# A change to a kernel

A Trainium2 kernel in raw Bass. Each change is traced through the code before it is run; then its result is given, and at the end why.

## The inputs

From the reference program:

~~~python
kernel_name = 'mk_gnn_ffn_d2_gnn_r8_3aae04'
~~~

The reference program's inputs, by name, type and shape:

~~~text
x: float32 [2500, 256]
src: int32 [40000]
dst: int32 [40000]
edge_type_8: int32 [40000]
L0_gnn_W1: float32 [8, 256, 256]
L0_gnn_self_w1: float32 [256, 256]
L0_gnn_b1: float32 [256]
L0_gnn_W2: float32 [8, 256, 256]
L0_gnn_self_w2: float32 [256, 256]
L0_gnn_b2: float32 [256]
L0_ffn_Wg: float32 [8, 256]
L0_ffn_bg: float32 [8]
L0_ffn_W1: float32 [8, 1024, 256]
L0_ffn_b1: float32 [8, 1024]
L0_ffn_W2: float32 [8, 256, 1024]
L0_ffn_b2: float32 [8, 256]
L1_gnn_W1: float32 [256, 256]
L1_gnn_b1: float32 [256]
L1_gnn_W2: float32 [256, 256]
L1_gnn_b2: float32 [256]
L1_gnn_W3: float32 [256, 128]
L1_gnn_b3: float32 [128]
L1_gnn_Wp: float32 [128, 256]
L1_gnn_bp: float32 [256]
L1_ffn_Wr: float32 [256, 8]
L1_ffn_br: float32 [8]
L1_ffn_ln_g: float32 [8, 256]
L1_ffn_ln_b: float32 [8, 256]
L1_ffn_W1: float32 [8, 256, 1024]
L1_ffn_b1: float32 [8, 1024]
L1_ffn_W2: float32 [8, 1024, 256]
L1_ffn_b2: float32 [8, 256]
~~~

## The kernel

This version passes the check below. Parts that the changes do not touch are left out, as marked.

~~~python
from collections import namedtuple
from contextlib import ExitStack, contextmanager
import concourse.bass as bass
from concourse import mybir
F32 = mybir.dt.float32
U32 = mybir.dt.uint32
F16 = mybir.dt.float16
F32R = mybir.dt.float32r
I32 = mybir.dt.int32
ALU = mybir.AluOpType
ACT = mybir.ActivationFunctionType
AX = mybir.AxisListType
# ... lines 13 to 15 left out
KD = D // P
TILES = -(-NODES // P)
# ... lines 18 to 20 left out
ETILES = -(-EDGES // P)
# ... lines 22 to 29 left out
RINGROWS = 32
# ... lines 31 to 42 left out
WINDOW = 6
# ... lines 44 to 46 left out
COUNTWORK = WINDOW * P + KEYS // 2 + NPAD
LOADS = 4
XROWS = 4
STRIPS = 3
NODEW = (0, KD * D, 2 * KD * D, 2 * KD * D + KD * D // 2, 2 * KD * D + KD * D // 2 + D)
ACCW = D + 1
E = 8
H = 1024
# ... lines 55 to 57 left out
MTILES = (NPAD * TOPK + E * (P - 1)) // P
SLOTS = MTILES * P
W1E = KD * H
UNITW = KD * H
W2E = HC * D
WE = W1E + W2E
RING = E // 2
# ... lines 65 to 71 stand in the diff
BIASW = H + D
ROWS = NPAD + P
EPS = 1e-5
NEG = -3.0e38
RELW = KD * (REL + 1) * D
# ... lines 77 to 83 left out
class Chain:
    def __init__(self, eng, sem, base=0):
        self.eng, self.sem, self.base, self.n = eng, sem, base, 0
    def __call__(self, ins):
        ins.then_inc(self.sem, 1)
        self.n += 1
        self.eng.wait_ge(self.sem, self.base + self.n)
class Count:
    def __init__(self, sem):
        self.sem, self.base = sem, 0
def build(nc, a, out):
    with ExitStack() as ctx:
        Program(nc, a, out, ctx).run()
class Program:
    def __init__(self, nc, a, out, ctx):
        self.nc, self.a, self.out = nc, a, out
        def sb(name, shape, dt=F32):
            return ctx.enter_context(nc.sbuf_tensor(name, shape, dt))
# ... lines 102 to 104 left out
        self.wgate = sb("w_gate", [P, KD * E])
# ... lines 106 to 126 left out
        self.texp = sb("tile_expert", [1, MTILES + E], I32)
        self.window = sb("window", [1, NARROWS], I32)
        self.uncounted = sb("uncounted", [1, 1], I32)
        self.column = sb("column", [P, 4])
        self.iota_e = sb("iota_e", [P, TILES * E])
        self.ps = [ctx.enter_context(nc.psum_tensor(f"ps{b}", [P, 512], F32)) for b in range(8)]
        self.gate = ctx.enter_context(nc.semaphore("gate"))
# ... lines 134 to 139 stand in the diff
        self.sets = [[ctx.enter_context(nc.semaphore(f"set{k}_{n}")) for n in range(SET)] for k in range(2)]
        self.turn = 0
        self.scopes = 0
        self.pace = lambda: None
# ... lines 144 to 152 left out
        self.split_weights = dram("split_weights", [(UNITS + LATE) // 2, P, 2 * WE])
# ... lines 154 to 163 left out
    def scoped(self, ctx, name, cols):
        self.scopes += 1
        return ctx.enter_context(self.nc.sbuf_tensor(f"{name}_{self.scopes}", [P, cols], F32))
    @contextmanager
    def relational_memory(self):
        with ExitStack() as ctx:
            halves = self.scoped(ctx, "relation_halves", 2 * RELW + 4 * D)
# ... lines 171 to 173 left out
            rest = self.scoped(ctx, "relation_rest", RING * 2 * WE - 2 * RELW - 4 * D)
            self.stage = [rest[:, s * REL * D:(s + 1) * REL * D] for s in range(2)]
            self.rows = rest[:, 0:RINGROWS * ACCW]
            self.raw = rest[:, RINGROWS * ACCW:RINGROWS * ACCW + RELW]
            self.rest = rest[:, RINGROWS * ACCW + RELW:]
            self.units = [rest[:, 2 * REL * D:2 * REL * D + 2 * UNITW], self.rest[:, 0:2 * UNITW]]
            self.late_unit = [self.rest[:, k * UNITW:(k + 1) * UNITW] for k in range(2)]
            self.next_stage = [self.rest[:, 2 * UNITW + s * REL * D:2 * UNITW + (s + 1) * REL * D] for s in range(2)]
            yield
    @contextmanager
    def ring_memory(self):
        with ExitStack() as ctx:
            self.big = self.scoped(ctx, "ring", RING * 2 * WE)
            self.rows = self.big[:, 0:RINGROWS * D]
            self.count_work = self.big[:, RINGROWS * D:RINGROWS * D + COUNTWORK]
            self.late_unit = [self.big[:, RINGROWS * D + COUNTWORK + k * UNITW:RINGROWS * D + COUNTWORK + (k + 1) * UNITW] for k in range(2)]
            at = RINGROWS * D + COUNTWORK + 2 * UNITW
            self.first_logits = self.big[:, at:at + TILES * E]
            yield
    @contextmanager
    def count_memory(self):
        with ExitStack() as ctx:
            f32r = lambda name, cols: self.scoped(ctx, name, cols)[:, :].bitcast(F32R)
            strip = self.scoped(ctx, "strip", NPAD // 2)
            self.strips = [s.bitcast(F16) for s in (self.slots[:, 0:NPAD // 2], self.slots[:, NPAD // 2:NPAD], strip[:, :])]
            self.node_raw = self.slots[:, 0:NODEW[-1]]
            self.ident_high = f32r("ident_high", P)
            self.blocks = [f32r("blocks", NPAD) for _ in range(2)]
            self.node_split = [f32r("node_weights", NODEW[-1]) for _ in range(2)]
            turned = f32r("turned", 4 * D)
# ... lines 204 to 209 stand in the diff
        with ExitStack() as ctx:
            self.scratch = self.scoped(ctx, "scratch", SCRATCH)
            self.stats = self.scratch[:, 0:TILES * 6]
            self.row_stats = self.scratch[:, SCRATCH - TILES * 6:SCRATCH]
            slots = self.slots = self.scoped(ctx, "slots", SLOTCOLS)
            self.onehots = slots[:, 0:HOTROWS * GROUP * P]
            sc = self.scratch
# ... lines 217 to 223 left out
    def run(self):
# ... lines 225 to 239 left out
        with self.working(), self.count_memory():
            self.statistics(second=True)
            self.transform(self.prep_norm, self.node_groups(0), self.tab_node, halves=True, keep=True)
            for layer in range(3):
                self.node_layer(layer)
# ... lines 245 to 248 left out
    def mixture(self, m):
        self.statistics(fetch=lambda eng: self.first_split(eng, m))
        self.transform(self.prep_norm, self.gate_groups(m), self.tab_node, kept=True, fetch=self.store_x(self.out))
        self.route(m)
    def constants(self):
        nc = self.nc
        with self.stage_block() as (block, sem):
            masked = sem("masked")
            @block.gpsimd
            def _(pool):
                nc.gpsimd.memset(self.x[:, (TILES - 1) * D:TILES * D], 0.0)
                nc.gpsimd.memset(self.acc[:, :].rearrange("p (t w) -> p t w", w=ACCW)[:, :, D:ACCW], 0.0)
                nc.gpsimd.iota(self.iota_e[:, :], [[0, TILES], [1, E]], base=-E, channel_multiplier=0,
                               allow_small_or_imprecise_dtypes=True)
                nc.gpsimd.memset(self.ident[:, :], 0.0).then_inc(masked, 1)
                nc.gpsimd.memset(self.tri[:, :], 1.0).then_inc(masked, 1)
# ... lines 265 to 267 left out
                pool.wait_ge(masked, 2)
# ... lines 269 to 272 left out
    def fetch_x(self, sp, loaded):
        x = self.a["x"]
        xv = self.x[:, 0:(TILES - 1) * D].rearrange("p (t d) -> p t d", d=D)
        sp.dma_start(xv, x[0:(TILES - 1) * P, :].rearrange("(t p) d -> p t d", p=P)).then_inc(loaded, 16)
        sp.dma_start(self.x[0:LAST, (TILES - 1) * D:TILES * D], x[(TILES - 1) * P:NODES, :]).then_inc(loaded, 16)
# ... lines 278 to 284 left out
    def both(self, *fetches):
        return lambda sp, loaded: sum(f(sp, loaded) for f in fetches)
    def edge_layout(self, fetch):
        nc, a = self.nc, self.a
        W = ECH * P
        with ExitStack() as ctx:
            names = ("dst", "src", "edge_type_8")
            big = self.rest
            at = [big[:, k * W:(k + 1) * W].bitcast(I32) for k in range(5)]
            raw, whole, part = at[0:3], at[3], at[4]
# ... lines 295 to 301 left out
            sc = self.scratch
# ... lines 303 to 313 left out
            block, sem = ctx.enter_context(self.stage_block())
            (fetched, variance, rooted, x_loaded, padded, loaded, link, numbered, compared, bounded, counted, based, spread_ready, spread,
             keys_ready, turned, chosen, placed, ranked, done) = sem(
                "fetched", "variance", "rooted", "x_loaded", "padded", "loaded", "link", "numbered", "compared", "bounded", "counted", "based",
                "spread_ready", "spread", "keys_ready", "turned", "chosen", "placed", "ranked", "done")
            @block.gpsimd
            def _(pool):
                for r, fill in zip(raw, (NPAD - 1, 0, 0)):
                    nc.gpsimd.memset(r[:, (ECH - 1) * P:ECH * P], fill).then_inc(padded, 1)
                nc.gpsimd.iota(number, [[P, ECH]], base=1, channel_multiplier=1, allow_small_or_imprecise_dtypes=True).then_inc(numbered, 1)
# ... lines 324 to 327 left out
            def _(sp):
                sp.wait_ge(padded, 3)
                for r, name in zip(raw, names):
                    full = a[name][0:EFULL * P].rearrange("(t e) -> t e", e=P)
                    for c in range(ECH):
                        k = min(P, EFULL - c * P)
                        sp.dma_start(r[0:k, c * P:(c + 1) * P], full[c * P:c * P + k, :]).then_inc(loaded, 16)
                    k = EFULL - (ECH - 1) * P
                    sp.dma_start(r[k:k + 1, (ECH - 1) * P:(ECH - 1) * P + EREST],
                                 a[name][EFULL * P:EDGES].rearrange("(t e) -> t e", t=1)).then_inc(loaded, 16)
# ... lines 338 to 340 left out
            def _(dve):
                step = Chain(dve, link)
                v = nc.vector
                dve.wait_ge(loaded, 16 * 3 * (ECH + 1))
# ... lines 345 to 381 left out
                dve.wait_ge(numbered, 1)
# ... lines 383 to 398 left out
                dve.wait_ge(spread, 1)
# ... lines 400 to 406 left out
                v.tensor_reduce(batch_col, tmp[:, 0:ECH * GROUPS].rearrange("p (c g) -> p c g", c=ECH), AX.X, ALU.add).then_inc(ranked, 1)
# ... lines 408 to 435 left out
            def _(pe):
# ... lines 437 to 456 left out
                t.matmul(ps[4][0:1, 0:PLACES + 1], self.ones[0:TILES, 0:1], rows3[0:TILES, :], start=True, stop=True).then_inc(spread, 1)
# ... lines 458 to 462 left out
                pe.wait_ge(ranked, 1)
# ... lines 464 to 471 left out
    def small(self, to, of, rows=KD, bias=None, bias_to=None):
        def fetch(sp, loaded):
            sp.dma_start(to.rearrange("p (k o) -> p k o", k=rows), of.rearrange("(k p) o -> p k o", p=P)).then_inc(loaded, 16)
            if bias is not None:
                row = self.bias[:, 0:bias.shape[0]] if bias_to is None else bias_to
                sp.dma_start(row, self.spread(bias)).then_inc(loaded, 16)
            return 1 + (bias is not None)
        return fetch
    def relational(self, of, self_of, bias=None):
        to, own = self.raw[:, 0:KD * REL * D], self.raw[:, KD * REL * D:RELW]
        to, of = to.rearrange("p (k r o) -> p k r o", k=KD, r=REL), of.rearrange("r (k p) o -> p k r o", p=P)
        def fetch(sp, loaded):
            for k in range(KD):
                self.pace()
                sp.dma_start(to[:, k], of[:, k]).then_inc(loaded, 16)
# ... lines 487 to 491 left out
    def spread(self, row):
        return row.rearrange("(a n) -> a n", a=1).to_broadcast([P, row.shape[0]])
    def statistics(self, second=False, fetch=None):
        nc = self.nc
        x3 = self.x[:, :].rearrange("p (t d) -> p t d", d=D)
        with self.stage_block() as (block, sem):
            link, variance, rooted, first_in, fetched, node_high = sem("link", "variance", "rooted", "first_in", "fetched", "node_high")
# ... lines 499 to 501 left out
            def _(sp):
# ... lines 503 to 506 left out
                a, raw = self.a, self.node_raw
# ... lines 508 to 541 left out
            def _(act):
                if second:
                    act.wait_ge(first_in, 16)
                    nc.scalar.activation(self.node_split[0][:, 0:NODEW[1]], self.node_raw[:, 0:NODEW[1]], ACT.Copy).then_inc(node_high, 1)
                self.root(act, variance, rooted)
                if second:
                    act.wait_ge(fetched, 16 * 9)
                    nc.scalar.activation(self.node_split[0][:, NODEW[1]:], self.node_raw[:, NODEW[1]:], ACT.Copy).then_inc(node_high, 1)
# ... lines 550 to 586 left out
    def load_strip(self, sp, layer, b):
        n = (layer * TILES + b) % STRIPS
        return sp.dma_start(self.strips[n], self.tab_counts[b % TILES]).then_inc(self.strip_in[n], 16)
    def strip_of(self, eng, layer, b):
        n = layer * TILES + b
        eng.wait_ge(self.strip_in[n % STRIPS], 16 * (n // STRIPS + 1))
# ... lines 593 to 646 left out
    def transformation(self, sem, prep, groups, table, relu=False, chunks=KD, halves=False, kept=False, fetch=None, keep=False, split=None, x_bias=None):
# ... lines 648 to 659 left out
        if splits:
            unit_in, unit_stored = ([sem(f"{n}{s}") for s in range(2)] for n in ("unit_in", "unit_stored"))
            unit_high, unit_low, part_high, part_low = sem("unit_high", "unit_low", "part_high", "part_low")
            raw, half = ([self.units[k][:, u * UNITW:(u + 1) * UNITW] for u in range(2)] for k in range(2))
# ... lines 664 to 666 left out
        def vector(dve):
# ... lines 668 to 672 left out
            def take(i):
# ... lines 674 to 677 left out
                if halves:
# ... lines 679 to 684 left out
                    if relu:
                        v.scalar_tensor_tensor(out=low, in0=p, scalar=0.0, in1=high, op0=ALU.max, op1=ALU.subtract).then_inc(hT_ready, 1)
                    else:
                        v.tensor_tensor(low, p, high, ALU.subtract).then_inc(hT_ready, 1)
# ... lines 689 to 692 left out
            def low_part(g):
                dve.wait_ge(part_high, g + 1)
                v.tensor_tensor(part(self.relw[1], g).bitcast(F32R), part(self.raw, g), part(self.relw[0], g).bitcast(F32R),
                                ALU.subtract).then_inc(part_low, 1)
# ... lines 697 to 699 left out
            for i in range(TILES):
# ... lines 701 to 706 left out
                if splits and i % 2 == 0 and 2 <= i < 2 * per_split + 2:
                    u = i // 2 - 1
                    dve.wait_ge(unit_high, u + 1)
                    v.tensor_tensor(raw[u % 2].bitcast(F32R), raw[u % 2], half[u % 2].bitcast(F32R), ALU.subtract).then_inc(unit_low, 1)
# ... lines 711 to 745 left out
        def scalar(act):
            def load_unit(u):
                act.dma_start(raw[u % 2], self.a["ffn_units"][split * per_split + u]).then_inc(unit_in[u % 2], 16)
            def store_unit(u):
                s, w = u % 2, split * per_split + u
                act.wait_ge(unit_low, u + 1)
                to = self.split_weights[w // 2].rearrange("p (h w c) -> p h w c", h=2, w=2)[:, :, w % 2, :]
                act.dma_start(to[:, 0, :], half[s]).then_inc(unit_stored[s], 16)
                act.dma_start(to[:, 1, :], raw[s]).then_inc(unit_stored[s], 16)
            def unit_step(i):
                u = i // 2
                if i % 2 == 1:
                    if 0 <= u - 1 < per_split:
                        store_unit(u - 1)
                    if u < per_split:
                        act.wait_ge(unit_in[u % 2], 16 * (u // 2 + 1))
                        nc.scalar.activation(half[u % 2].bitcast(F32R), raw[u % 2], ACT.Copy).then_inc(unit_high, 1)
# ... lines 763 to 765 left out
            if splits:
                for u in range(2):
                    load_unit(u)
                for g in range(ng):
                    nc.scalar.activation(part(self.relw[0], g).bitcast(F32R), part(self.raw, g), ACT.Copy).then_inc(part_high, 1)
            for i in range(TILES):
                if kept:
                    act.wait_ge(rows_ready, i + 1)
                    nc.scalar.activation(self.acc_tile(i), self.hn[i % 2][:, :], ACT.Copy).then_inc(rows_kept, 1)
# ... lines 775 to 787 left out
        def sync(sp):
# ... lines 789 to 791 left out
            if keep:
                for b in range(STRIPS):
                    self.load_strip(sp, 0, b)
                for n in range(STRIPS):
# ... lines 796 to 822 left out
    def aggregate_and_transform(self):
# ... lines 824 to 830 left out
        with self.stage_block() as (block, sem):
            onehot_ready, landed, consumed, summed, added, ones_set = sem(
                "onehot_ready", "landed", "consumed", "summed", "added", "ones_set")
            squared = sem("squared")
            unit_in, unit_high, unit_low, unit_stored, part_high, part_low = sem(
                "unit_in", "unit_high", "unit_low", "unit_stored", "part_high", "part_low")
            rows_ready, turned, high_ready, hT_ready, bank_full, staged = sem(
                "rows_ready", "turned", "high_ready", "hT_ready", "bank_full", "staged")
# ... lines 839 to 845 stand in the diff
                g.base += 16 * sum(t // GROUP % RINGBATCHES == s for t in range(ETILES))
            steps = STEPS * TILES
            def complete(b):
                return min(STEPS * (b + 1) + SLACK - 1, GROUPS - 1)
            def bank(n, w):
# ... lines 851 to 867 left out
            def _(act):
                def load_unit(u):
                    if u:
                        act.wait_ge(unit_stored, 32 * u)
                    act.dma_start(raw, self.a["ffn_units"][units[u]]).then_inc(unit_in, 16)
                def unit_to_high(u):
                    act.wait_ge(unit_in, 16 * (u + 1))
                    nc.scalar.activation(high.bitcast(F32R), raw, ACT.Copy).then_inc(unit_high, 1)
                def store_unit(u):
                    w = units[u]
                    act.wait_ge(unit_low, u + 1)
                    to = self.split_weights[w // 2].rearrange("p (h w c) -> p h w c", h=2, w=2)[:, :, w % 2, :]
                    act.dma_start(to[:, 0, :], high).then_inc(unit_stored, 16)
                    act.dma_start(to[:, 1, :], raw).then_inc(unit_stored, 16)
                def put(n):
# ... lines 883 to 889 left out
                    nc.scalar.activation(self.next_stage[s][:, (k - 1) * 512:k * 512], bank(n, 512), ACT.Copy).then_inc(bank_free[n % OUTBANKS], 1)
# ... lines 891 to 910 left out
                for g in range(STEPS):
                    nc.scalar.activation(part(self.relw[0], g).bitcast(F32R), part(self.raw, g), ACT.Copy).then_inc(part_high, 1)
                for g in range(steps + lag):
# ... lines 914 to 917 left out
                    u = g // UNITSTEP
                    if u < len(units):
                        if g % UNITSTEP == UNITSTEP // 2:
                            unit_to_high(u)
                        if g % UNITSTEP == UNITSTEP // 2 + 1:
                            store_unit(u)
                        if g % UNITSTEP == UNITSTEP - 1 and u + 1 < len(units):
                            load_unit(u + 1)
                act.wait_ge(unit_stored, 32 * len(units))
# ... lines 927 to 937 left out
            def _(dve):
                v = nc.vector
                def add(g):
                    at = dve.value_load(self.bucket[0:1, g:g + 1], min_val=0, max_val=(TILES - 1) * ACCW)
                    to = self.acc[:, bass.ds(at, wide)]
# ... lines 943 to 952 left out
                def take(b):
# ... lines 954 to 959 left out
                    v.scalar_tensor_tensor(out=low, in0=psT[:, 0:D], scalar=0.0, in1=high, op0=ALU.max, op1=ALU.subtract).then_inc(hT_ready, 1)
# ... lines 961 to 964 left out
                def low_part(g):
                    dve.wait_ge(part_high, g + 1)
                    v.tensor_tensor(part(self.relw[1], g).bitcast(F32R), part(self.raw, g), part(self.relw[0], g).bitcast(F32R),
                                    ALU.subtract).then_inc(part_low, 1)
                def unit_to_low(u):
                    dve.wait_ge(unit_high, u + 1)
                    v.tensor_tensor(raw.bitcast(F32R), raw, high.bitcast(F32R), ALU.subtract).then_inc(unit_low, 1)
# ... lines 972 to 1062 left out
    def aggregate_and_gate(self):
# ... lines 1064 to 1066 left out
        with self.stage_block() as (block, sem):
            onehot_ready, landed, consumed, summed, added, emptied, unit_high, unit_low = sem(
                "onehot_ready", "landed", "consumed", "summed", "added", "emptied", "unit_high", "unit_low")
            link, degree, rooted, squared = sem("link", "degree", "rooted", "squared")
# ... lines 1071 to 1076 left out
            raw, high = self.late_unit
# ... lines 1078 to 1085 left out
            first_unit, units = UNITS, LATE // 2
# ... lines 1087 to 1122 left out
            def _(act):
                def load_unit(u):
                    act.dma_start(raw, self.a["ffn_units"][first_unit + u]).then_inc(unit_in, 16)
                def unit_to_high(u):
                    act.wait_ge(unit_in, 16 * (u + 1))
                    nc.scalar.activation(high.bitcast(F32R), raw, ACT.Copy).then_inc(unit_high, 1)
                def store_unit(u):
# ... lines 1130 to 1133 left out
                    act.dma_start(to[:, 1, :], raw).then_inc(unit_stored, 16)
                def take_counts(k):
# ... lines 1136 to 1139 left out
                    for g in range(2):
                        to = strips[b % 2][:, g * (NPAD // 2):(g + 1) * (NPAD // 2)].rearrange("p (g c) -> p g c", c=P)
                        nc.scalar.activation(to[:, :, q * NARROW:(q + 1) * NARROW],
                                             self.ps[BANKS + k % 2 * 2 + g][:, 0:half].rearrange("p (g c) -> p g c", c=NARROW),
                                             ACT.Copy).then_inc(bank_out, 1)
# ... lines 1145 to 1168 left out
                def take_turned(b):
# ... lines 1170 to 1172 left out
                    nc.scalar.activation(self.hT[b % 2][:, :], psT[:, 0:D], ACT.Copy).then_inc(hT_ready, 1)
                def take_logits(b):
                    act.wait_ge(logits_full, b + 1)
                    nc.scalar.activation(self.first_logits[:, b * E:(b + 1) * E], psG[:, 0:E], ACT.Copy).then_inc(logits_out, 1)
# ... lines 1177 to 1198 left out
                act.wait_ge(unit_stored, 32 * units)
# ... lines 1200 to 1213 left out
            def _(dve):
                v = nc.vector
                step = Chain(dve, link)
                def add(g):
                    at = dve.value_load(self.bucket[0:1, g:g + 1], min_val=0, max_val=(TILES - 1) * ACCW)
# ... lines 1219 to 1223 left out
                def unit_to_low(u):
                    dve.wait_ge(unit_high, u + 1)
                    v.tensor_tensor(raw.bitcast(F32R), raw, high.bitcast(F32R), ALU.subtract).then_inc(unit_low, 1)
                def count_hots(k):
                    at = dve.value_load(self.window[0:1, k:k + 1], min_val=0, max_val=ETILES - WINDOW)
# ... lines 1229 to 1330 left out
    def gate_again(self):
        nc = self.nc
        x3 = self.x[:, :].rearrange("p (t d) -> p t d", d=D)
        with self.stage_block() as (block, sem):
            again = self.transformation(sem, self.prep_norm, self.gate_groups(0), self.tab_node, kept=True, fetch=self.store_x(self.xsum))
            x_loaded, link, variance, rooted = sem("x_loaded", "link", "variance", "rooted")
# ... lines 1337 to 1353 left out
            def _(dve):
                with self.when(dve, False):
                    v = nc.vector
                    step = Chain(dve, link)
# ... lines 1358 to 1368 left out
    def gathering(self, sem, table, width):
# ... lines 1370 to 1372 left out
        gathered, before = [g.sem for g in self.regathered], [g.base for g in self.regathered]
# ... lines 1374 to 1394 left out
        def vector(dve):
# ... lines 1396 to 1405 left out
            for g in range(GROUPS):
                if g + HOTROWS - 1 < GROUPS:
                    onehots(g + HOTROWS - 1)
                at = dve.value_load(self.bucket[0:1, g:g + 1], min_val=0, max_val=(TILES - 1) * ACCW)
                to = self.acc[:, bass.ds(at, width)]
# ... lines 1411 to 1429 left out
    def node_layer(self, layer):
        nc = self.nc
        width = self.node_width(layer)
        final = layer == 2
        wide = D if final else self.node_width(layer + 1)
        chunks = width // P
        weights = self.node_weights(layer + 1)
        groups = self.project_groups() if final else self.node_groups(layer + 1)
        psD, psT, psM = self.ps[0:2], self.ps[2:4], self.ps[4:6]
        half = NPAD // 2
        begin, end = (2 if layer else 0), (TILES if final else TILES + 2)
        bias = [self.bias_turned[:, 2 * layer + k:2 * layer + k + 1] for k in range(chunks)]
        x3 = self.x[:, :].rearrange("p (t d) -> p t d", d=D)
        with self.stage_block() as (block, sem):
# ... lines 1444 to 1464 stand in the diff
                    gather.gpsimd(pool)
            @block.scalar
            def _(act):
                def block_first(b):
                    strip = self.strip_of(act, layer, b)
                    if b >= 2:
                        act.wait_ge(dense_full, b - 1)
                    nc.scalar.activation(self.blocks[b % 2][:, 0:half], strip[:, 0:half], ACT.Copy).then_inc(blocks_first, 1)
# ... lines 1473 to 1478 left out
                def turned_high(b):
# ... lines 1480 to 1482 left out
                    nc.scalar.activation(self.row_halves[b % 2][0][:, 0:width], self.hT[b % 2][:, 0:width], ACT.Copy).then_inc(high_ready, 1)
                def next_high(b):
                    act.wait_ge(moved, b + 1)
                    nc.scalar.activation(self.node_tile(layer + 1, b)[:, 0:wide], psM[b % 2][:, 0:wide], ACT.Identity,
                                         scale=self.dinv[:, b:b + 1]).then_inc(row_high, 1)
                with self.when(act, True):
                    for b in range(begin, 2):
                        block_first(b)
                    for b in range(TILES):
                        low_half(b)
                        if b and not final:
                            next_high(b - 1)
# ... lines 1495 to 1503 stand in the diff
                v = nc.vector
                def block_last(b):
                    strip = self.strip_of(dve, layer, b)
                    if b >= 2:
                        dve.wait_ge(dense_full, b - 1)
                    v.tensor_copy(self.blocks[b % 2][:, half:NPAD], strip[:, half:NPAD]).then_inc(blocks_last, 1)
# ... lines 1510 to 1515 left out
                def turned_low(b):
# ... lines 1517 to 1524 left out
                    v.tensor_tensor(low[:, 0:width], whole[:, 0:width], high[:, 0:width], ALU.subtract).then_inc(turned_ready, 1)
                def next_low(b):
                    if final:
# ... lines 1528 to 1534 left out
                    high, low = (self.node_tile(layer + 1, b)[:, k * wide:(k + 1) * wide] for k in range(2))
                    v.scalar_tensor_tensor(out=low, in0=psM[b % 2][:, 0:wide], scalar=self.dinv[:, b:b + 1], in1=high,
                                           op0=ALU.mult, op1=ALU.subtract).then_inc(row_done, 1)
                with self.when(dve, True):
                    for b in range(begin, 2):
                        block_last(b)
                    for b in range(TILES):
                        whole_row(b)
                        if b:
                            next_low(b - 1)
# ... lines 1545 to 1552 stand in the diff
                        dve.wait_ge(move.freed, TILES)
                        v.tensor_tensor(x3, x3, self.acc[:, :].rearrange("p (t w) -> p t w", w=ACCW)[:, :, 0:D], ALU.add).then_inc(row_done, 1)
                        dve.wait_ge(row_done, 1)
                        x_bias = self.wsmall[:, D:2 * D].rearrange("p (t d) -> p t d", t=1).broadcast_to([P, TILES, D])
                        v.tensor_tensor(x3, x3, x_bias, ALU.add)
            @block.tensor
            def _(pe):
                def dense(b, tiles):
                    to = psD[b % 2][:, 0:2 * width]
                    if tiles[0] == 0:
                        if b >= 2:
                            pe.wait_ge(rows_ready, b - 1)
                        nc.tensor.matmul(to, self.ident_high, self.node_tile(layer, b), start=True, stop=False)
                        if b >= begin:
                            pe.wait_ge(blocks_first, b + 1 - begin)
                    elif b >= begin:
                        pe.wait_ge(blocks_last, b + 1 - begin)
                    for g in tiles:
                        last = nc.tensor.matmul(to, self.blocks[b % 2][:, g * P:(g + 1) * P], self.node_tile(layer, g),
# ... lines 1572 to 1604 left out
    def when(self, eng, exact):
        uncounted = eng.value_load(self.uncounted[0:1, 0:1], min_val=0, max_val=1)
        with eng.If(uncounted == (0 if exact else 1)):
            yield
    def load_split(self, eng, e, n, loaded):
        to = self.big[:, :].rearrange("p (h s w) -> p s h w", h=2, s=RING)[:, e % RING]
        eng.dma_start(to, self.split_weights[n].rearrange("p (h w) -> p h w", h=2)).then_inc(loaded, 16)
    def load_half(self, eng, half, e, loaded):
        to = self.big[:, :].rearrange("p (h s w) -> p h s w", h=2, s=RING)[:, half, e]
        eng.dma_start(to, self.split_weights[UNITS // 2 + RING + e].rearrange("p (h w) -> p h w", h=2)[:, half]).then_inc(loaded, 16)
    def first_lows(self, eng):
# ... lines 1616 to 1622 stand in the diff
            else:
                self.load_split(eng, e, UNITS // 2 + e, self.experts_loaded)
    def second_split(self, eng, m):
        for e in range(RING // 2, RING):
            if m == 0:
                self.load_half(eng, 0, e, self.experts_late)
            else:
                self.load_split(eng, e, UNITS // 2 + e, self.experts_late)
    def route(self, m):
        nc, n = self.nc, TILES * E
        sc = self.scratch
        names = ("eq", "oh1", "oh2", "m2nd", "both", "tot", "sa", "sb", "excl", "pos")
        eq, oh1, oh2, rest, both, tot, sa, sb_, excl, pos = (sc[:, (k + 1) * n:(k + 2) * n] for k in range(len(names)))
        L = sc[:, 0:n]
        at = (len(names) + 1) * n
        m1, m2, i1, i2, t1, t2 = (sc[:, at + k * TILES:at + (k + 1) * TILES] for k in range(6))
# ... lines 1639 to 1644 stand in the diff
        over = lambda t: t.rearrange("p (t o) -> p t o", o=1).broadcast_to([P, TILES, E])
        per = lambda t: t.rearrange("p (o e) -> p o e", o=1).broadcast_to([P, TILES, E])
        half = TILES // 2
        width = 2 * MTILES
        hv = [self.x[:, k * TILES * width:(k + 1) * TILES * width] for k in range(TOPK)]
        eqh = self.x[:, 2 * TILES * width:2 * TILES * width + TILES * MTILES]
        at = 2 * TILES * width + TILES * MTILES
        number, hi, lo, where = (self.x[:, at + k * TILES:at + (k + 1) * TILES] for k in range(4))
# ... lines 1653 to 1660 stand in the diff
                nc.gpsimd.iota(spare, [[0, 1]], base=NPAD + 1, channel_multiplier=1,
# ... lines 1662 to 1668 stand in the diff
                    for to, name in zip(self.expert_norm(), ("L1_ffn_lngT", "L1_ffn_lnbT")):
                        sp.dma_start(to, self.a[name]).then_inc(bias_in, 16)
                sp.wait_ge(biased, 1)
                self.second_split(sp, m)
                sp.wait_ge(self.experts_loaded, 16 * (RING + (m + 1) * (RING // 2)))
                sp.wait_ge(bias_in, 16 * (RING + 2 * m))
            @block.scalar
            def _(act):
                act.wait_ge(to_exp, 1)
                if m == 0:
                    nc.scalar.activation(t1, t1, ACT.Exp).then_inc(exp_done, 1)
                else:
                    nc.scalar.activation(L, L, ACT.Exp).then_inc(exp_done, 1)
            @block.vector
            def _(dve):
                v = nc.vector
                step = Chain(dve, link)
                def best(of, value, place, onehot):
                    step(v.tensor_reduce(value, g3(of), AX.X, ALU.max))
                    step(v.tensor_tensor(g3(eq), g3(of), over(value), ALU.is_equal))
# ... lines 1689 to 1695 stand in the diff
                    step(v.tensor_reduce(m1, g3(L), AX.X, ALU.max))
                    v.tensor_tensor(g3(L), g3(L), over(m1), ALU.subtract).then_inc(to_exp, 1)
                    dve.wait_ge(exp_done, 1)
                    step(v.tensor_reduce(t1, g3(L), AX.X, ALU.add))
# ... lines 1700 to 1704 left out
                v.tensor_tensor(both, oh1, oh2, ALU.add).then_inc(masked, 1)
                w1, w2 = self.wcomb[:, 0:TILES], self.wcomb[:, TILES:2 * TILES]
                if m == 0:
                    v.tensor_tensor(t1, m2, m1, ALU.subtract).then_inc(to_exp, 1)
                    dve.wait_ge(exp_done, 1)
# ... lines 1710 to 1717 left out
                dve.wait_ge(ranked, 1)
                step(v.tensor_copy(tot, self.ps[1][:, 0:n]))
                a, b, d = tot, sa, 1
                while d < TILES:
                    step(v.tensor_copy(b[:, 0:d * E], a[:, 0:d * E]))
                    step(v.tensor_tensor(b[:, d * E:n], a[:, d * E:n], a[:, 0:n - d * E], ALU.add))
                    a, b, d = b, (sb_ if b is sa else sa), 2 * d
                step(v.tensor_tensor(excl, a, tot, ALU.subtract))
                step(v.tensor_single_scalar(ni, a[:, n - E:n], float(P - 1), ALU.add))
# ... lines 1727 to 1729 left out
                while d < E:
                    step(v.tensor_copy(b[:, 0:d], a[:, 0:d]))
                    step(v.tensor_tensor(b[:, d:E], a[:, d:E], a[:, 0:E - d], ALU.add))
                    a, b, d = b, (eb if b is ea else ea), 2 * d
                step(v.tensor_tensor(ts, a, nt, ALU.subtract))
# ... lines 1735 to 1737 left out
                dve.wait_ge(numbered, 2)
# ... lines 1739 to 1742 left out
                for k, (oh, w) in enumerate(((oh1, w1), (oh2, w2))):
# ... lines 1744 to 1753 left out
                    for u in range(2):
                        if k:
                            dve.wait_ge(unit_done, u + 1)
                        v.tensor_tensor(lows[u].rearrange("p (t c) -> p t c", c=P), over_lows, wide(lo[:, u * half:(u + 1) * half], P),
                                        ALU.is_equal).then_inc(low_ready, 1)
                step(v.tensor_scalar(row[0], self.iota[0:1, 0:MTILES], a[0:1, 0:1], None, ALU.is_ge))
                for e in range(1, E - 1):
                    step(v.scalar_tensor_tensor(out=row[e % 2], in0=self.iota[0:1, 0:MTILES], scalar=a[0:1, e:e + 1],
                                                in1=row[(e - 1) % 2], op0=ALU.is_ge, op1=ALU.add))
                step(v.tensor_copy(self.texp[:, 0:MTILES], row[(E - 2) % 2]))
                step(v.tensor_single_scalar(self.texp[:, MTILES:MTILES + E], a[0:1, 0:E], 1.0, ALU.add))
                dve.wait_ge(unit_done, 2 * TOPK)
# ... lines 1766 to 1772 left out
            def _(pe):
                pe.wait_ge(masked, 1)
                nc.tensor.matmul(self.ps[0][:, 0:n], self.tri[:, :], both, start=True, stop=True)
                nc.tensor.matmul(self.ps[1][:, 0:n], self.ones[:, :], both, start=True, stop=True).then_inc(ranked, 1)
                for k in range(TOPK):
                    for u in range(2):
                        pe.wait_ge(low_ready, k * 2 + u + 1)
# ... lines 1780 to 1784 left out
                        last.then_inc(unit_done, 1)
    def fetch_bias(self, eng, m, e, loaded):
        s = e % RING
        row = self.a[f"L{m}_ffn_b12"][e:e + 1, :].to_broadcast([P, BIASW])
        eng.dma_start(self.acc[:, s * BIASW:(s + 1) * BIASW], row).then_inc(loaded, 16)
    def expert_norm(self):
        return [self.hn[0][:, k * E * KD:(k + 1) * E * KD] for k in range(2)]
    def experts(self, m, to):
# ... lines 1793 to 1796 left out
        with ExitStack() as memory, self.stage_block() as (block, sem):
            halves = self.scoped(memory, "halves", SLOTCOLS)
            hT_high, hT_low = (halves[:, k * H:(k + 1) * H].bitcast(F32R) for k in range(2))
            xT_high, xT_low = (halves[:, 2 * H + k * D:2 * H + (k + 1) * D].bitcast(F32R) for k in range(2))
            h = self.scoped(memory, "whole", H)[:, :]
# ... lines 1802 to 1907 left out
            def _(dve):
                def take_x(i):
# ... lines 1910 to 1919 left out
                    nc.vector.tensor_tensor(xT_low, whole, xT_high, ALU.subtract).then_inc(xT_ready, 1)
                def take_low(i):
                    for b in range(2):
                        dve.wait_ge(g_ready, i * 2 + (b + 1))
                        nc.vector.tensor_tensor(hT_low[:, b * 512:(b + 1) * 512], hT[:, b * 512:(b + 1) * 512],
                                                hT_high[:, b * 512:(b + 1) * 512], ALU.subtract).then_inc(hT_ready, 1)
# ... lines 1926 to 1954 left out
            def _(act):
# ... lines 1956 to 1962 left out
                def scale_y(i):
# ... lines 1964 to 1967 left out
                    nc.scalar.activation(yout[s], ysum[s], ACT.Copy, scale=self.wslot[:, i:i + 1]).then_inc(y_ready, 1)
# ... lines 1969 to 1973 left out
def kernel(**inputs):
# ... lines 1975 to 1992 left out
    units = []
# ... lines 1994 to 2006 left out
~~~

## The check

Each version is built for the chip and then run in the instruction-level simulator with its race detector on. The run must end, and the outputs must be finite and agree with the reference within bounds. A version can fail by a data race, a semaphore race, a deadlock, NaN or inf, wrong values, a read of memory that it has not written, or a refusal by the build. The simulator fills memory that was never written with NaN and refuses most reads of bytes that still belong to an earlier tile.

## Change 1, to the kernel above

~~~diff
--- before.py
+++ after.py
@@ -65,7 +65,8 @@
 UNITS = 2 * (E - RING) * 2
 LATE = 2 * RING * 2
 LATESTEP = 11
-UNITSTEP = 6
+UNITSTEP = 10
+PIECE = UNITW // 4
 STEPS = 5
 SLACK = 1
 OUTBANKS = 3
@@ -134,6 +135,7 @@
         self.strip_in = [ctx.enter_context(nc.semaphore(f"strip_in{s}")) for s in range(STRIPS)]
         self.experts_loaded = ctx.enter_context(nc.semaphore("experts_loaded"))
         self.experts_late = ctx.enter_context(nc.semaphore("experts_late"))
+        self.gate_bias_in = ctx.enter_context(nc.semaphore("gate_bias_in"))
         self.gathered = [Count(ctx.enter_context(nc.semaphore(f"gathered{s}"))) for s in range(RINGROWS)]
         self.regathered = [Count(ctx.enter_context(nc.semaphore(f"regathered{s}"))) for s in range(BACKROWS)]
         self.added = [Count(ctx.enter_context(nc.semaphore(f"added_to_rows{s}"))) for s in range(2)]
@@ -204,6 +206,9 @@
             self.row_halves = [[turned[:, (s * 2 + k) * D:(s * 2 + k + 1) * D] for k in range(2)] for s in range(2)]
             self.node_rows = [f32r("node_rows", TILES * 2 * D) for _ in range(2)]
             self.rows = self.node_rows[1][:, 0:BACKROWS * D].bitcast(F32)
+            pieces = self.scoped(ctx, "weight_pieces", 3 * PIECE)
+            self.piece_raw = [pieces[:, k * PIECE:(k + 1) * PIECE] for k in range(2)]
+            self.piece_high = pieces[:, 2 * PIECE:3 * PIECE]
             yield
     @contextmanager
     def working(self):
@@ -839,7 +844,7 @@
             bank_free = [sem(f"bank_free{s}") for s in range(OUTBANKS)]
             stored = [sem(f"stored{s}") for s in range(2)]
             raw, high = self.late_unit
-            units = list(range(UNITS + LATE // 2, UNITS + LATE)) + list(range(UNITS // 2, UNITS))
+            units = list(range(UNITS + LATE // 2, UNITS + LATE))
             gathers = self.gathered
             gathered, before = [g.sem for g in gathers], [g.base for g in gathers]
             for s, g in enumerate(gathers):
@@ -1444,21 +1449,60 @@
             gather = self.gathering(sem, self.node_table(layer), width)
             move = self.transformation(sem, self.prep_scaled(layer), groups, None if final else self.node_table(layer + 1), relu=True,
                                        chunks=chunks, halves=True)
+            piece_high, piece_low = sem("piece_high", "piece_low")
+            piece_in, piece_stored = ([sem(f"{n}{s}") for s in range(2)] for n in ("piece_in", "piece_stored"))
+            first_piece = layer * TILES
+            pieces = max(0, min(TILES, UNITS // 2 * 4 - first_piece))
             (blocks_first, blocks_last, dense_full, low_summed, rows_ready, rows_turned, high_ready, whole_ready, turned_ready, moved,
              row_high, row_done) = sem(
                 "blocks_first", "blocks_last", "dense_full", "low_summed", "rows_ready", "rows_turned", "high_ready", "whole_ready",
                 "turned_ready", "moved", "row_high", "row_done")
+            def high_piece(act, n):
+                act.wait_ge(piece_in[n % 2], 16 * (n // 2 + 1))
+                if n:
+                    act.wait_ge(piece_stored[(n - 1) % 2], 32 * ((n - 1) // 2 + 1))
+                nc.scalar.activation(self.piece_high.bitcast(F32R), self.piece_raw[n % 2], ACT.Copy).then_inc(piece_high, 1)
+            def low_piece(dve, n):
+                dve.wait_ge(piece_high, n + 1)
+                raw = self.piece_raw[n % 2]
+                nc.vector.tensor_tensor(raw.bitcast(F32R), raw, self.piece_high.bitcast(F32R), ALU.subtract).then_inc(piece_low, 1)
             @block.sync
             def _(sp):
+                def load_piece(n):
+                    u, q = (first_piece + n) // 4, (first_piece + n) % 4
+                    if n >= 2:
+                        sp.wait_ge(piece_stored[n % 2], 32 * (n // 2))
+                    sp.dma_start(self.piece_raw[n % 2], self.a["ffn_units"][UNITS // 2 + u][:, q * PIECE:(q + 1) * PIECE]).then_inc(piece_in[n % 2], 16)
+                def store_piece(n):
+                    u, q = (first_piece + n) // 4, (first_piece + n) % 4
+                    w = UNITS // 2 + u
+                    to = self.split_weights[w // 2].rearrange("p (h w q c) -> p h w q c", h=2, w=2, q=4)[:, :, w % 2, q, :]
+                    sp.wait_ge(piece_low, n + 1)
+                    sp.dma_start(to[:, 0, :], self.piece_high).then_inc(piece_stored[n % 2], 16)
+                    sp.dma_start(to[:, 1, :], self.piece_raw[n % 2]).then_inc(piece_stored[n % 2], 16)
+                if pieces:
+                    load_piece(0)
                 with self.when(sp, True):
-                    for b in range(STRIPS, TILES if final else TILES + STRIPS):
-                        if b - STRIPS >= begin:
-                            sp.wait_ge(blocks_first, b - STRIPS - begin + 1)
-                            sp.wait_ge(blocks_last, b - STRIPS - begin + 1)
-                        self.load_strip(sp, layer, b)
+                    for i in range(TILES):
+                        b = i + STRIPS
+                        if b < (TILES if final else TILES + STRIPS):
+                            if i >= begin:
+                                sp.wait_ge(blocks_first, i - begin + 1)
+                                sp.wait_ge(blocks_last, i - begin + 1)
+                            self.load_strip(sp, layer, b)
+                        if i + 1 < pieces:
+                            load_piece(i + 1)
+                        if i < pieces:
+                            store_piece(i)
                 with self.when(sp, False):
+                    for n in range(pieces):
+                        if n + 1 < pieces:
+                            load_piece(n + 1)
+                        store_piece(n)
                     gather.sync(sp)
                     move.sync(sp)
+                for k in range(2 if pieces else 0):
+                    sp.wait_ge(piece_stored[k], 32 * (pieces // 2))
             @block.gpsimd
             def _(pool):
                 with self.when(pool, False):
@@ -1495,9 +1539,13 @@
                         if b + 2 < end:
                             block_first(b + 2)
                         turned_high(b)
+                        if b < pieces:
+                            high_piece(act, b)
                     if not final:
                         next_high(TILES - 1)
                 with self.when(act, False):
+                    for n in range(pieces):
+                        high_piece(act, n)
                     move.scalar(act)
             @block.vector
             def _(dve):
@@ -1545,8 +1593,12 @@
                         if b + 2 < end:
                             block_last(b + 2)
                         turned_low(b)
+                        if b < pieces:
+                            low_piece(dve, b)
                     next_low(TILES - 1)
                 with self.when(dve, False):
+                    for n in range(pieces):
+                        low_piece(dve, n)
                     gather.vector(dve)
                     move.vector(dve)
                     if final:
@@ -1616,7 +1668,11 @@
         for e in range(RING):
             self.pace()
             self.load_half(eng, 1, e, self.experts_loaded)
+    def gate_bias(self):
+        at = 11 * TILES * E + 6 * TILES + 4 * E
+        return self.scratch[:, at:at + E]
     def first_split(self, eng, m):
+        eng.dma_start(self.gate_bias(), self.spread(self.a[("L0_ffn_bg", "L1_ffn_br")[m]])).then_inc(self.gate_bias_in, 16)
         for e in range(RING // 2):
             if m == 0:
                 self.load_half(eng, 0, e, self.experts_loaded)
@@ -1639,6 +1695,7 @@
         at += 6 * TILES
         nt, ea, eb, ts, gb = (sc[:, at + k * E:at + (k + 1) * E] for k in range(5))
         at += 5 * E
+        gb = self.gate_bias()
         ni = sc[:, at:at + E].bitcast(I32)
         row = [sc[0:1, at + E + k * MTILES:at + E + (k + 1) * MTILES] for k in range(2)]
         g3 = lambda t: t.rearrange("p (t e) -> p t e", e=E)
@@ -1653,8 +1710,8 @@
         spare, empty, found = self.x[:, at + 4 * TILES:at + 4 * TILES + 1], eqh[:, 0:MTILES], eqh[:, MTILES:2 * MTILES]
         lows = [self.slots[:, u * half * P:(u + 1) * half * P] for u in range(2)]
         with self.stage_block() as (block, sem):
-            biased, link, loaded, bias_in, to_exp, exp_done, masked, ranked, numbered, low_ready, unit_done = sem(
-                "biased", "link", "loaded", "bias_in", "to_exp", "exp_done", "masked", "ranked", "numbered", "low_ready", "unit_done")
+            biased, link, bias_in, to_exp, exp_done, masked, ranked, numbered, low_ready, unit_done = sem(
+                "biased", "link", "bias_in", "to_exp", "exp_done", "masked", "ranked", "numbered", "low_ready", "unit_done")
             @block.gpsimd
             def _(pool):
                 nc.gpsimd.iota(number, [[P, TILES]], base=1, channel_multiplier=1, allow_small_or_imprecise_dtypes=True).then_inc(numbered, 1)
@@ -1662,7 +1719,6 @@
                                allow_small_or_imprecise_dtypes=True).then_inc(numbered, 1)
             @block.sync
             def _(sp):
-                sp.dma_start(gb, self.spread(self.a[("L0_ffn_bg", "L1_ffn_br")[m]])).then_inc(loaded, 16)
                 for e in range(RING):
                     self.fetch_bias(sp, m, e, bias_in)
                 if m == 1:
@@ -1689,7 +1745,7 @@
                     step(v.tensor_tensor(eq, eq, self.iota_e[:, :], ALU.mult))
                     step(v.tensor_reduce(place, g3(eq), AX.X, ALU.min))
                     step(v.tensor_tensor(g3(onehot), g3(self.iota_e[:, :]), over(place), ALU.is_equal))
-                dve.wait_ge(loaded, 16)
+                dve.wait_ge(self.gate_bias_in, 16 * (m + 1))
                 v.tensor_tensor(g3(L), g3(self.logits(m)), per(gb), ALU.add).then_inc(biased, 1)
                 dve.wait_ge(biased, 1)
                 if m == 1:
~~~

### Trace

1. Hunks in order.
- `UNITSTEP` goes from 6 to 10, and `PIECE = UNITW // 4` is new.
- A new persistent semaphore `gate_bias_in`.
- `count_memory` gains `weight_pieces`, with `piece_raw[0..1]` and `piece_high`.
- `aggregate_and_transform` splits only units 24..31 (UNITS = LATE = 16). Units 8..15 leave it.
- `node_layer` gets six semaphores, `high_piece`, `low_piece`, `load_piece`, `store_piece`, a rewritten SP strip loop and final SP waits.
- ACT and DVE call the piece functions in both `when` branches.
- `gate_bias()` names an address in `scratch`, and `first_split` loads it there.
- `route` drops `loaded` and its DMA, and waits on `gate_bias_in`.

2. Coverage of the removed units. `UNITS // 2 * 4` is 32 pieces. `first_piece = layer * TILES`, and the value of `TILES` is not printed. The old schedule needed 16 units of 6 steps within `STEPS * TILES + lag`; `route` cuts the tiles into two equal halves, so `TILES` is even. TILES = 20 is consistent (`steps` = 100). Layer 0 then takes pieces 0..19, layer 1 takes 20..31 and layer 2 takes `max(0, min(20, -8))` = 0. With `w = UNITS // 2 + u`, u runs 0..7, so units 8..15 are all written once.

3. Is `pieces // 2` right in the final wait? With 20 pieces each parity has 10 stores of 32, and the wait is 320. With 12 pieces it is 192. Both are even, so the last stores are covered. An odd `TILES` would leave one store out, but `half = TILES // 2` with `lo[:, u * half:(u + 1) * half]` for two u already requires an even count.

4. Address of the pieces. `"p (h w q c) -> p h w q c"` with h=2, w=2, q=4 gives c = 2·WE/16. W1E = W2E makes WE = 2·UNITW, so c = UNITW/4 = `PIECE`. The slice `[:, :, w % 2, q, :]` is [P, 2, PIECE], and the source slice `q * PIECE` has the same column order. The layout matches the old `store_unit`.

5. Piece handshake, n = 0. SP loads `piece_raw[0]`, ACT waits `piece_in[0]` 16 and writes `piece_high`; DVE waits `piece_high` 1 and subtracts in place; SP waits `piece_low` 1 and stores twice (32).
- n = 1: ACT also waits `piece_stored[0]` 32 before overwriting `piece_high`.
- n = 2: SP waits `piece_stored[0]` 32 before refilling `piece_raw[0]`.
- n = 19: load waits `piece_stored[1]` at 32·9 (pieces 1..17); ACT waits `piece_stored[0]` at 32·10 (piece 18).

Could later DMAs satisfy an earlier count, the hazard the Trainium skill's "DMA: Bandwidth & Descriptors" describes for shared semaphores? Store n+2 requires low n+2, hence load n+2, hence the full 32 of store n. Each 32 is the complete pair, so no partial fill can cross. `piece_in` behaves alike.

6. Does the SP loop deadlock? At i, SP waits for blocks i, loads strip i+3, loads piece i+1 and then waits `piece_low` i+1. ACT at iteration b needs strip b+2, issued at SP iteration b-1, which follows store b-2, which needs DVE's `low_piece(b-2)` at an earlier iteration. `high_piece(b)` needs load b, also at SP iteration b-1. `low_piece(b)` follows `turned_low(b)` and needs only ACT iteration b. Each dependence listed here points back or to the same iteration in order. PE's order is partly left out, yet the blocks that `dense(b+2)` waits for are those of ACT's and DVE's iteration b, issued before the pieces. No cycle appears.

7. Strip loop equivalence. Old: b from 3, waiting where b-3 >= begin. New: i = b-3 with `i >= begin`. The final layer stops at b < TILES as before. Counts are unchanged.

8. The other branch. SP runs all pieces, then `gather.sync` and `move.sync`; ACT and DVE also run all pieces first. Pool may start gathering, but into `node_rows[1]`, not `weight_pieces`. The final waits sit outside both branches and hold for either.

9. Operand rules. `low_piece` and `high_piece` repeat the dtypes of `unit_to_low` and `unit_to_high`: SBUF operands on 128 partitions. DMA is plain F32 on SP.

10. Space, with D = 256 and TILES = 20, per partition in `count_memory`: strip 5120, ident 512, blocks 20480, node weights 12288, turned 4096, node rows 81920, together 124416; pieces add 3·512·4 = 6144, making 130560. `ring_memory` alone takes RING·2·WE·4 = 131072. If both sit above the same `working` allocations, which the left-out `run` lines do not fully show, the new peak stays 512 bytes below one that already fits.

11. Semaphore supply. Stage semaphores come from `sets` of `SET` entries; `SET` is not printed and not changed. `node_layer` adds six. Whether a set has room cannot be formed here. This remains a risk.

12. `UNITSTEP` = 10: eight units end with high at g = 75 and store at g = 76, below 100. `act.wait_ge(unit_stored, 32 * len(units))` follows the shorter list.

13. Gate bias address: `11 * TILES * E + 6 * TILES + 4 * E` equals the old gb, after L and ten names, six TILES columns and nt, ea, eb, ts. `first_split` must run once per m, because `experts_loaded` counts its two loads per m; the wait `16 * (m + 1)` therefore fits.

14. Do columns 1912..1919 get written between `first_split` and `route`? `stats` covers 0..119. `row_stats` covers the last 120 columns of `scratch`. Route's own layout would end near 1920 + 8 + 2·47 = 2022; were `SCRATCH` exactly that, `row_stats` would start at 1902 and cover gb. Neither `SCRATCH` nor the use of `row_stats` during those stages is printed. A clash is possible but nothing printed establishes it.

15. Removed `loaded` wait in `route`: its only consumer was the DVE wait, replaced by `gate_bias_in`. `route` writes nothing to gb before the add.

16. Weighing. The printed handshakes close. The riskiest new access is the early write of `gate_bias()` into `scratch`, ordered to its reader by `dve.wait_ge(self.gate_bias_in, 16 * (m + 1))`; the open points are `row_stats` overlap (a race) and `SET` (a refusal). The forecast is a pass, with a data race as the likeliest alternative.

Verdict before the run: it passes the check (chance of passing: 72 in 100).

### Result

The version passed the check. It also gave the right result on a Trainium2 chip.

## Why change 1 passed

A near version failed with a semaphore race:

~~~text
SemaphoreRace: Activation (I-49520) waits for semaphore $208 set1_15 >= 16, which can be met by SP (I-46648) (incremented it to 16) and also by SP (I-46663) (incremented it to 32): on hardware the wait may pass after either.
~~~

From that version to this one:

~~~diff
--- before.py
+++ after.py
@@ -1450,5 +1450,6 @@
             move = self.transformation(sem, self.prep_scaled(layer), groups, None if final else self.node_table(layer + 1), relu=True,
                                        chunks=chunks, halves=True)
-            piece_in, piece_high, piece_low, piece_stored = sem("piece_in", "piece_high", "piece_low", "piece_stored")
+            piece_high, piece_low = sem("piece_high", "piece_low")
+            piece_in, piece_stored = ([sem(f"{n}{s}") for s in range(2)] for n in ("piece_in", "piece_stored"))
             first_piece = layer * TILES
             pieces = max(0, min(TILES, UNITS // 2 * 4 - first_piece))
@@ -1458,7 +1459,7 @@
                 "turned_ready", "moved", "row_high", "row_done")
             def high_piece(act, n):
-                act.wait_ge(piece_in, 16 * (n + 1))
+                act.wait_ge(piece_in[n % 2], 16 * (n // 2 + 1))
                 if n:
-                    act.wait_ge(piece_stored, 32 * n)
+                    act.wait_ge(piece_stored[(n - 1) % 2], 32 * ((n - 1) // 2 + 1))
                 nc.scalar.activation(self.piece_high.bitcast(F32R), self.piece_raw[n % 2], ACT.Copy).then_inc(piece_high, 1)
             def low_piece(dve, n):
@@ -1471,6 +1472,6 @@
                     u, q = (first_piece + n) // 4, (first_piece + n) % 4
                     if n >= 2:
-                        sp.wait_ge(piece_stored, 32 * (n - 1))
-                    sp.dma_start(self.piece_raw[n % 2], self.a["ffn_units"][UNITS // 2 + u][:, q * PIECE:(q + 1) * PIECE]).then_inc(piece_in, 16)
+                        sp.wait_ge(piece_stored[n % 2], 32 * (n // 2))
+                    sp.dma_start(self.piece_raw[n % 2], self.a["ffn_units"][UNITS // 2 + u][:, q * PIECE:(q + 1) * PIECE]).then_inc(piece_in[n % 2], 16)
                 def store_piece(n):
                     u, q = (first_piece + n) // 4, (first_piece + n) % 4
@@ -1478,6 +1479,6 @@
                     to = self.split_weights[w // 2].rearrange("p (h w q c) -> p h w q c", h=2, w=2, q=4)[:, :, w % 2, q, :]
                     sp.wait_ge(piece_low, n + 1)
-                    sp.dma_start(to[:, 0, :], self.piece_high).then_inc(piece_stored, 16)
-                    sp.dma_start(to[:, 1, :], self.piece_raw[n % 2]).then_inc(piece_stored, 16)
+                    sp.dma_start(to[:, 0, :], self.piece_high).then_inc(piece_stored[n % 2], 16)
+                    sp.dma_start(to[:, 1, :], self.piece_raw[n % 2]).then_inc(piece_stored[n % 2], 16)
                 if pieces:
                     load_piece(0)
@@ -1501,6 +1502,6 @@
                     gather.sync(sp)
                     move.sync(sp)
-                if pieces:
-                    sp.wait_ge(piece_stored, 32 * pieces)
+                for k in range(2 if pieces else 0):
+                    sp.wait_ge(piece_stored[k], 32 * (pieces // 2))
             @block.gpsimd
             def _(pool):
~~~

The easiest place to break was the double-buffered load of `piece_raw`. SP issues `load_piece(i + 1)` before `store_piece(i)`, so two loads can be in flight at once. Split by parity, `piece_in[n % 2]` and `piece_stored[n % 2]` keep each count attributable: load n, for n >= 2, first passes `sp.wait_ge(piece_stored[n % 2], 32 * (n // 2))`. That needs store n-2, hence `piece_low`, `piece_high`, and ACT's wait on load n-2. So no second load is in flight on the semaphore ACT is waiting for.

The near version had one `piece_in`, incremented by 16 by every load, and ACT waited `16 * (n + 1)`. Loads 0 and 1 were ordered by nothing. The message fits this: an Activation wait for >= 16, which SP's increment to 16 or to 32 can meet. `set1_15` is not tied to a name in print, but the lines that differ touch only `piece_in` and `piece_stored`. ACT waits on `piece_stored` only for `32 * n` with n at least 1, so the wait for 16 is `act.wait_ge(piece_in, 16 * (n + 1))` at n = 0.

The deciding rule comes from the message, and the DMA page agrees: two DMAs in flight on one semaphore can fill a count together, so a wait that counts only one of them needs one semaphore per in-flight slot. On the chip the near version could read a partly landed piece; not run.

The trace in hindsight. The forecast was right. Step 5 decided it: each slot has its own `piece_in`, and a refill of either slot waits for the full 32 of the previous store there, which together close the risk the near version met. Step 2's TILES = 20 is a guess, and so are the figures built on it in steps 3, 5, 10, 12 and 14; the parity argument of step 5 does not depend on it, and step 3's evenness rests on `half = TILES // 2`, itself only suggestive. Step 6 leans on left-out PE lines. Steps 11 and 14 left `SET` and the `row_stats` overlap open; the pass settles that the build had room for the semaphores and that the simulator found no clash on the run's path. Branches not taken in that run remain untested.

To carry over. When a change double-buffers DMA loads with the next load issued before the current one is consumed, check that each in-flight slot has its own semaphore, unless every wait counts all the loads in flight, and that the slot's next DMA waits for the consumer of the last.
